# A change to a kernel

A Trainium2 kernel in raw Bass. Each change is traced through the code before it is run; then its result is given, and at the end why.

## The inputs

From the reference program:

~~~python
kernel_name = 'mk_conv_attn_hybrid_d4_conv_nchw512_r4_86cd5a'
~~~

The reference program's inputs, by name, type and shape:

~~~text
x: float32 [16, 128, 32, 32]
L0_conv_w_channel: float32 [1, 1, 5]
L0_conv_w_spatial: float32 [1, 2, 5, 5]
L0_conv_w_temporal: float32 [1, 1, 5]
L1_conv_w1: float32 [1, 3, 3, 3]
L1_conv_w2: float32 [1, 1, 3, 3]
L1_conv_fc1_w: float32 [8, 128]
L1_conv_fc2_w: float32 [128, 8]
L2_attn_Wq: float32 [128, 128]
L2_attn_Wk: float32 [128, 32]
L2_attn_Wv: float32 [128, 32]
L2_attn_Wo: float32 [128, 128]
L2_ffn_Wg: float32 [128, 8]
L2_ffn_bg: float32 [8]
L2_ffn_W1: float32 [8, 128, 512]
L2_ffn_b1: float32 [8, 512]
L2_ffn_W2: float32 [8, 256, 128]
L2_ffn_b2: float32 [8, 128]
L3_attn_wq_w: float32 [128, 128]
L3_attn_wq_b: float32 [128]
L3_attn_wk_w: float32 [128, 128]
L3_attn_wk_b: float32 [128]
L3_attn_wv_w: float32 [128, 128]
L3_attn_wv_b: float32 [128]
L3_attn_phazor_re: float32 [8, 16]
L3_attn_phazor_im: float32 [8, 16]
L3_attn_amplitude: float32 [8]
L3_attn_last_conv_re: float32 [8, 16, 16]
L3_attn_last_conv_im: float32 [8, 16, 16]
L3_ffn_Wg: float32 [128, 8]
L3_ffn_bg: float32 [8]
L3_ffn_W1: float32 [8, 128, 192]
L3_ffn_b1: float32 [8, 192]
L3_ffn_W2: float32 [8, 192, 128]
L3_ffn_b2: float32 [8, 128]
~~~

## The kernel

This version passes the check below. Parts that the changes do not touch are left out, as marked.

~~~python
from contextlib import ExitStack
import concourse.bass as bass
from concourse import mybir
F32 = mybir.dt.float32
BF16 = mybir.dt.bfloat16
U32 = mybir.dt.uint32
I32 = mybir.dt.int32
ALU = mybir.AluOpType
ACT = mybir.ActivationFunctionType
AX = mybir.AxisListType
P = 128
IMAGES = 16
C = 128
SIDE = 32
PX = SIDE * SIDE
TOK = IMAGES * PX
TILES = PX // P
HALF = 512
# ... lines 19 to 25 left out
def ds(at, n):
    return bass.ds(at, n)
def allocator(nc, ctx):
    semaphores = []
    def sb(name, shape, dt=F32):
        return ctx.enter_context(nc.sbuf_tensor(name, shape, dt))
    def ps(name, shape, dt=F32):
        return ctx.enter_context(nc.psum_tensor(name, shape, dt))
    def sem(name):
        semaphores.append(nc.alloc_semaphore(name))
        return semaphores[-1]
# ... lines 37 to 40 left out
    return sb, ps, sem
# ... lines 42 to 44 left out
TIME = 8
PER_STEP = IMAGES // TIME
TAPS = 5
EPS_G = 1e-5
CH_GROUP = 4
SQUEEZED = 8
def convolution_stage(nc, T, ident, slots_in, nothing, cleared, dram):
    with ExitStack() as ctx:
        sb, ps, sem = allocator(nc, ctx)
        X = sb("a_x", [P, IMAGES * PX])
# ... lines 55 to 61 stand in the diff
        both = sb("a_both", [P, 2, IMAGES])
        group = sb("a_group", [P, P])
        tmp = sb("a_tmp", [P, IMAGES])
        scale = sb("a_scale", [P, IMAGES])
        shift = sb("a_shift", [P, IMAGES])
        mhalf = sb("a_mhalf", [P, IMAGES])
        eps = sb("a_eps", [P, IMAGES])
# ... lines 69 to 77 stand in the diff
        w_ch = sb("a_w_ch", [P, TAPS])
        w_t = sb("a_w_t", [P, TAPS])
        w_sp = sb("a_w_sp", [2 * SIDE, TAPS * TAPS])
# ... lines 81 to 101 stand in the diff
        squeezed = sb("a_squeezed", [SQUEEZED, IMAGES])
        expo = sb("a_expo", [P, IMAGES])
        gate = sb("a_gate", [P, IMAGES])
# ... lines 105 to 112 stand in the diff
        step = sem("a_step")
        moments = sem("a_moments")
        grouped = sem("a_grouped")
        variance = sem("a_variance")
        scale_step = sem("a_scale_step")
# ... lines 118 to 123 stand in the diff
        maps_done = sem("a_maps_done")
        map_out = sem("a_map_out")
# ... lines 126 to 136 stand in the diff
        fc2_done = sem("a_fc2_done")
        exp_done = sem("a_exp_done")
        gated = sem("a_gated")
        flipped = sem("a_flipped")
        flip_used = sem("a_flip_used")
        passed = sem("a_passed")
        WEIGHTS = 7
        block = ctx.enter_context(nc.Block())
        @block.sync
        def _(sp):
            x_v = dram["x"].rearrange("(t i) c h w -> t c i (h w)", i=PER_STEP)
            for t in range(TIME):
                sp.dma_start(X[:, t * PER_STEP * PX:(t + 1) * PER_STEP * PX]
                             .rearrange("c (i p) -> c i p", p=PX), x_v[t]).then_inc(x_in[t], 16)
            sp.dma_start(w_ch[:], dram["L0_conv_w_channel"][0].broadcast_to([P, TAPS])).then_inc(weights_in, 16)
            sp.dma_start(w_t[:], dram["L0_conv_w_temporal"][0].broadcast_to([P, TAPS])).then_inc(weights_in, 16)
            w_sp_v = dram["L0_conv_w_spatial"].rearrange("a c h w -> a c (h w)")
            for c in range(2):
                sp.dma_start(w_sp[c * SIDE:(c + 1) * SIDE, :],
                             w_sp_v[:, c].broadcast_to([SIDE, TAPS * TAPS])).then_inc(weights_in, 16)
            sp.dma_start(w1[:], dram["L1_conv_w1"].rearrange("a c h w -> a (c h w)").broadcast_to([P, 27])
                         ).then_inc(weights_in, 16)
            sp.dma_start(w2[:], dram["L1_conv_w2"].rearrange("a c h w -> a (c h w)").broadcast_to([P, 9])
                         ).then_inc(weights_in, 16)
            with nc.allow_non_contiguous_dma("two small matrices, turned"):
                sp.dma_start(fc1[:], dram["L1_conv_fc1_w"].rearrange("r c -> c r")).then_inc(weights_in, 16)
                sp.dma_start(fc2[:], dram["L1_conv_fc2_w"].rearrange("c r -> r c")).then_inc(weights_in, 16)
            sp.wait_ge(maps_done, 2)
            sp.dma_start(map_dram.rearrange("m i (h p) -> (i h) m p", h=2), maps[:]).then_inc(map_out, 16)
            sp.wait_ge(map_out, 16)
            sp.wait_ge(const, 11)
# ... lines 168 to 173 stand in the diff
        @block.gpsimd
        def _(pool):
            steps = [0]
            def made(ins):
                steps[0] += 1
                ins.then_inc(const, 1)
                pool.wait_ge(const, steps[0])
            made(pool.memset(mhalf[:], -0.5))
            made(pool.memset(eps[:], EPS_G))
            made(pool.memset(zero[:], 0.0))
            made(pool.memset(ones[:], 1.0))
            made(pool.affine_select(out=near[:], in_=ones[:], compare_op=ALU.is_equal, fill=0.0, base=2,
                                    pattern=[[-1, TAPS], [-1, P]], channel_multiplier=1))
            for c in range(2):
                made(pool.affine_select(out=near_y[c * SIDE:(c + 1) * SIDE], in_=ones[c * SIDE:(c + 1) * SIDE, :, 0:SIDE],
                                        compare_op=ALU.is_equal, fill=0.0, base=2,
                                        pattern=[[-1, TAPS], [-1, SIDE]], channel_multiplier=1))
            made(pool.memset(group[:], 1.0 / CH_GROUP))
            gv = group[:].rearrange("p (g k) -> p g k", k=CH_GROUP)
            made(pool.affine_select(out=gv, in_=gv, compare_op=ALU.is_ge, fill=0.0, base=0,
                                    pattern=[[-CH_GROUP, P // CH_GROUP], [0, CH_GROUP]], channel_multiplier=1))
            made(pool.affine_select(out=gv, in_=gv, compare_op=ALU.is_ge, fill=0.0, base=CH_GROUP - 1,
                                    pattern=[[CH_GROUP, P // CH_GROUP], [0, CH_GROUP]], channel_multiplier=-1))
            made(pool.memset(rows[:], 0.0))
            made(pool.memset(times[:], 0.0))
# ... lines 199 to 218 stand in the diff
            def link(ins):
# ... lines 220 to 249 stand in the diff
                    for h in range(2):
                        last = nc.vector.bn_stats(stats[:, i, h], X[:, i * PX + h * HALF:i * PX + (h + 1) * HALF])
            link(last)
# ... lines 253 to 282 stand in the diff
                window = times[:, k:k + TIME, :].rearrange("c t b -> c (t b)")
                if k == 0:
                    link(nc.vector.tensor_scalar(temporal[:], window, w_t[:, 0:1], None, ALU.mult))
                else:
# ... lines 287 to 368 stand in the diff
            dve.wait_ge(exp_done, 1)
            link(nc.vector.tensor_scalar(expo[:], expo[:], 1.0, None, ALU.add))
            link(nc.vector.reciprocal(gate[:], expo[:]))
            link(nc.vector.tensor_tensor(scale[:], scale[:], gate[:], ALU.mult))
            link(nc.vector.tensor_scalar(scale[:], scale[:], 1.0, None, ALU.add))
            nc.vector.tensor_tensor(shift[:], shift[:], gate[:], ALU.mult).then_inc(gated, 1)
            dve.wait_ge(gated, 2)
# ... lines 376 to 384 stand in the diff
                    act.wait_ge(u_added, t - 1)
                for k in range(PER_STEP):
# ... lines 387 to 398 stand in the diff
            pe.wait_ge(const, 15)
            pe.wait_ge(moments, 1)
            nc.tensor.matmul(ps_small[:, 0:2 * IMAGES], group[:], both[:].rearrange("p a i -> p (a i)"),
                             start=True, stop=True).then_inc(grouped, 1)
            for n in range(2 * IMAGES):
                if n % (2 * PER_STEP) == 0:
                    pe.wait_ge(spiked, n // (2 * PER_STEP) + 1)
                last = nc.tensor.matmul(ps_maps[:], picks[:, 31 - n:63 - n],
                                        spikes[:, n * HALF:(n + 1) * HALF],
# ... lines 408 to 430 stand in the diff
            pe.wait_ge(pooled, 1)
            nc.tensor.matmul(ps_small[0:SQUEEZED, 128:128 + IMAGES], fc1[:], z2[:], start=True, stop=True
                             ).then_inc(fc1_done, 1)
            pe.wait_ge(relu_done, 1)
# ... lines 435 to 447 stand in the diff
GROUP = HEADS // KV
DK = 16
STACK = 6 * DK
SPLIT_Q = (0, 0, 1, 0, 1, 2)
SPLIT_K = (0, 1, 0, 2, 1, 0)
STEPS = KV * 2 * TILES
PROBS = 2
MAXES = GROUP * TILES
MAX_FROM = 12
# ... lines 457 to 466 left out
def attention_stage(nc, T, route, slots_in, ident, dram):
    with ExitStack() as ctx:
        sb, ps, sem = allocator(nc, ctx)
# ... lines 470 to 479 left out
        stats = [sb(f"b_stats{k}", [P, TILES, 6]) for k in range(2)]
        mv = [sb(f"b_mv{k}", [P, TILES, 2]) for k in range(2)]
        shift = [sb(f"b_shift{k}", [P, TILES]) for k in range(2)]
# ... lines 483 to 506 left out
        w1 = sb("b_w1", [P, TILES])
# ... lines 508 to 517 left out
        ps_s = ps("b_ps_s", [P, 2, HALF])
        ps_m = ps("b_ps_m", [P, 2, PX])
        ps_o = ps("b_ps_o", [P, HALF])
        ps_x = ps("b_ps_x", [P, HALF])
        q_dram = nc.dram_tensor("b_q_parts", [2, 3, P, PX], BF16, kind="Internal").ap()
        k_dram = nc.dram_tensor("b_k_parts", [2, 3, KV * DK, PX], BF16, kind="Internal").ap()
        m_dram = nc.dram_tensor("b_m_parts", [2, 3, HEADS * PX], BF16, kind="Internal").ap()
        loaded = sem("b_loaded")
        wo_loaded = sem("b_wo_loaded")
        const = sem("b_const")
# ... lines 528 to 587 left out
        def images(eng, body):
# ... lines 589 to 592 left out
            with eng.Fori(1, IMAGES // 2 - 2) as pair:
# ... lines 594 to 604 left out
        def max_units(n, s):
            prepare, steps = parts_of(n)[1:]
            if s >= MAX_FROM:
                if not prepare:
                    return []
                image, first, last = n + 1, s - MAX_FROM, s - MAX_FROM
# ... lines 611 to 616 left out
            else:
                image, first, last = n, STEPS + s - MAX_FROM, STEPS + s - MAX_FROM
# ... lines 619 to 670 left out
        def _(pool):
            pool.memset(wo[:], 0.0).then_inc(wo_zero, 1)
            pool.memset(mhalf[:], -0.5).then_inc(const, 1)
            pool.memset(eps[:], EPS_T).then_inc(const, 1)
            pool.memset(zero[:], 0.0).then_inc(const, 1)
            pool.memset(vs[:], 1.0).then_inc(const, 1)
            pool.wait_ge(const, 4)
            pool.memset(ks[STACK:P, :, :], 1.0).then_inc(const, 1)
            pool.wait_ge(const, 5)
            pool.iota(iota[:], [[1, E]], base=0, channel_multiplier=0,
                      allow_small_or_imprecise_dtypes=True).then_inc(const, 1)
            pool.iota(route["base"][:], [[REGION, E]], base=0, channel_multiplier=0,
                      allow_small_or_imprecise_dtypes=True).then_inc(const, 1)
            pool.memset(ones[:], 1.0).then_inc(const, 1)
            pool.memset(taken[:], 0.0).then_inc(const, 1)
            pool.memset(earlier[:], 0.0).then_inc(const, 1)
            pool.wait_ge(const, 10)
            pool.affine_select(out=tri[:], in_=ones[:], compare_op=ALU.is_ge, fill=0.0, base=-1,
                               pattern=[[1, P]], channel_multiplier=-1).then_inc(const, 1)
            def scales(m, k):
                wait_apart(pool, mv_done[k], m + 1, passed)
                positive(pool, xn_done[k], 2 * m)
                nc.gpsimd.tensor_tensor(rstd[k][:], mv[k][:, :, 1], eps[:], ALU.add).then_inc(rstd_done[k], 1)
# ... lines 694 to 696 left out
                nc.gpsimd.tensor_tensor(shift[k][:], mv[k][:, :, 0], rstd[k][:], ALU.mult).then_inc(rstd_done[k], 1)
                pool.wait_ge(rstd_done[k], 4 * m + 3)
                nc.gpsimd.tensor_tensor(shift[k][:], zero[:], shift[k][:], ALU.subtract).then_inc(rstd_done[k], 1)
# ... lines 700 to 714 left out
            def part_three(dst, rows, m, k, half):
# ... lines 716 to 718 left out
                nc.gpsimd.tensor_tensor(dst[:, 2, cols], rest[0:rows, half, :], dst[:, 1, cols],
                                        ALU.subtract).then_inc(part3_done, 1)
# ... lines 721 to 770 left out
            pool.wait_ge(const, 11)
# ... lines 772 to 774 left out
        def _(dve):
# ... lines 776 to 798 left out
            def reduce_unit(m, kv, u):
                dve.wait_ge(m_ready, (2 * m + kv) * MAXES + u + 1)
                nc.vector.tensor_reduce(maxes[:, kv, u:u + 1], ps_m[:, u % 2], AX.X, ALU.max).then_inc(m_free, 1)
# ... lines 802 to 823 left out
            def gate(n):
# ... lines 825 to 837 left out
                nc.vector.tensor_tensor(gap[:], top[:, :, 1], top[:, :, 0], ALU.subtract).then_inc(g_step, 1)
# ... lines 839 to 932 left out
        def _(act):
# ... lines 934 to 937 left out
            def part_one(dst, rows, m, k, half, n, name, scale):
                act.wait_ge(x_ready, use(n, name) + 1)
                positive(act, stacked, 192 * m)
                nc.scalar.activation(dst[:, 0, half * HALF:half * HALF + HALF], ps_x[0:rows, :], ACT.Copy,
                                     scale=scale).then_inc(part1_done, 1)
# ... lines 943 to 987 left out
        def _(pe):
# ... lines 989 to 1034 left out
            def use_x(n, name):
# ... lines 1036 to 1062 left out
                elif name == "rank":
                    fill(n, "rank")
                    pe.wait_ge(prefix_step, (TILES + 1) * n)
                    counted = ps_x[:, 0:(TILES + 1) * E]
# ... lines 1067 to 1112 left out
def experts_stage(nc, route, slots_in, slots_out, nothing, cleared, ident, W1, b1, W2, b2, gated):
# ... lines 1114 to 1121 left out
    RING_X, RING_W, RING_B, RING_A, RING_L = 4, 4, 4, 2, 3
    STORE_LAG = RING_X + 1
    with ExitStack() as ctx:
        sb, ps, sem = allocator(nc, ctx)
# ... lines 1126 to 1169 left out
        const = sem(pre + "_const")
# ... lines 1171 to 1260 left out
        def _(dve):
            tt, tsc = nc.vector.tensor_tensor, nc.vector.tensor_scalar
            count = [0]
            def link(ins):
                count[0] += 1
                ins.then_inc(plan, 1)
                dve.wait_ge(plan, count[0])
# ... lines 1268 to 1290 left out
            for e in range(E):
                raw = w_raw[:, e % RING_L]
# ... lines 1293 to 1350 left out
        def _(act):
            for e in range(E):
                raw = w_raw[:, e % RING_L]
# ... lines 1354 to 1367 left out
            def first(j, u):
# ... lines 1369 to 1465 left out
def mixture_stage(nc, T, xT_dram, gates, ident, nothing, W1, b1, W2, b2, gated, out=None):
# ... lines 1467 to 1481 left out
    with ExitStack() as ctx:
        sb, ps, sem = allocator(nc, ctx)
# ... lines 1484 to 1497 left out
        spread = sb(pre + "_spread", [P, n_gates, P], F32R)
# ... lines 1499 to 1533 left out
        weighed = sem(pre + "_weighed")
# ... lines 1535 to 1648 left out
        def _(dve):
            steps = [0]
            def link(ins):
                steps[0] += 1
                ins.then_inc(set_up, 1)
                dve.wait_ge(set_up, steps[0])
# ... lines 1655 to 1662 left out
            def make_rows():
# ... lines 1664 to 1674 left out
                def wide(e, n):
# ... lines 1676 to 1679 left out
                else:
                    for u in range(n_units):
                        pair, i = u // 3, u % 3
# ... lines 1683 to 1738 left out
            def body(image, k):
                first = isinstance(image, int) and image == 0 and k == 0
# ... lines 1741 to 1774 left out
        def _(act):
# ... lines 1776 to 1800 left out
            def body(image, k):
                b = number(image, k)
                first = isinstance(image, int) and image == 0 and k == 0
# ... lines 1804 to 1834 left out
        def _(pe):
# ... lines 1836 to 1885 left out
            def body(image, k):
                first = isinstance(image, int) and image == 0 and k == 0
# ... lines 1888 to 1910 left out
HD = 8
# ... lines 1912 to 1921 left out
def decay_stage(nc, T, route, slots_out, xT_dram, gates, ident, dram):
    with ExitStack() as ctx:
        sb, ps, sem = allocator(nc, ctx)
# ... lines 1925 to 1934 left out
        signs = sb("d_signs", [P, P])
# ... lines 1936 to 1952 left out
        factor = sb("d_factor", [P, HD, P])
# ... lines 1954 to 1973 left out
        stats = [sb(f"d_stats{k}", [P, TILES, 6]) for k in range(2)]
        mv = [sb(f"d_mv{k}", [P, TILES, 2]) for k in range(2)]
        rstd = [sb(f"d_rstd{k}", [P, TILES]) for k in range(2)]
        shift = [sb(f"d_shift{k}", [P, TILES]) for k in range(2)]
        xn = [sb(f"d_xn{k}", [P, PX]) for k in range(2)]
        xT = [sb(f"d_xT{k}", [P, PX]) for k in range(2)]
        raw = sb("d_raw", [P, 2, HALF])
# ... lines 1981 to 1994 left out
        w1 = sb("d_w1", [P, TILES])
        w2 = sb("d_w2", [P, TILES])
# ... lines 1997 to 2007 left out
        const = sem("d_const")
# ... lines 2009 to 2051 left out
        def uses(n):
            finish, prepare, _ = parts_of(n)
            fills = (FIN3 if finish else {}) | (PREP3 if prepare else {})
            if isinstance(n, int) and n < 1:
                first = 0 if n < 0 else len(PREP3)
            elif isinstance(n, int) and n == IMAGES:
                first = (n - 2) * USES3 + 2 * len(PREP3) + len(FIN3)
            else:
                first = (n - 1) * USES3 + 2 * len(PREP3)
            return first, fills
        def use(n, name):
            first, fills = uses(n)
            return first + sorted(fills, key=fills.get).index(name)
        def fills_before(n, a, c):
            first, fills = uses(n)
# ... lines 2067 to 2119 left out
        def _(pool):
# ... lines 2121 to 2133 left out
            def made(ins):
                count[0] += 1
                ins.then_inc(const, 1)
                pool.wait_ge(const, count[0])
# ... lines 2138 to 2205 left out
        def _(dve):
            count = [0]
            def link(ins):
                count[0] += 1
                ins.then_inc(step, 1)
                dve.wait_ge(step, count[0])
# ... lines 2212 to 2315 left out
            def masked(w, c, g):
# ... lines 2317 to 2444 left out
        def _(act):
# ... lines 2446 to 2455 left out
            def normalise(m, k, half):
# ... lines 2457 to 2459 left out
                for j in range(half * TILES // 2, (half + 1) * TILES // 2):
                    nc.scalar.activation(xn[k][:, j * P:(j + 1) * P], T[:, ds(m * PX + j * P, P)], ACT.Identity,
                                         scale=rstd[k][:, j:j + 1], bias=shift[k][:, j:j + 1],
# ... lines 2463 to 2642 left out
        sb, _, sem = allocator(nc, ctx)
        T = sb("tokens", [P, TOK])
        ident = sb("ident", [P, P])
# ... lines 2646 to 2679 left out
def kernel(**inputs):
# ... lines 2681 to 2686 left out
    for name in _INS:
        a = _np.ascontiguousarray(inputs[name])
        arrays[f"in_{name}_dram"] = a
        dram[name] = nc.dram_tensor(f"in_{name}_dram", a.shape, _mybir.dt.from_np(a.dtype), kind="ExternalInput").ap()
# ... lines 2691 to 2697 left out
~~~

## The check

Each version is built for the chip and then run in the instruction-level simulator with its race detector on. The run must end, and the outputs must be finite and agree with the reference within bounds. A version can fail by a data race, a semaphore race, a deadlock, NaN or inf, wrong values, a read of memory that it has not written, or a refusal by the build. The simulator fills memory that was never written with NaN and refuses most reads of bytes that still belong to an earlier tile.

## Change 1, to the kernel above

~~~diff
--- before.py
+++ after.py
@@ -55,7 +55,6 @@
         spikes = sb("a_spikes", [P, IMAGES * PX], BF16)
         u = sb("a_u", [P, PER_STEP * PX])
         xh = T[:, 0:2 * PER_STEP * PX].rearrange("p (k x) -> p k x", k=2)
-        strips = T[:, 2 * PER_STEP * PX:2 * PER_STEP * PX + IMAGES * SIDE * 4]
         wide = T[:, TOK // 2:TOK // 2 + P * TAPS].rearrange("p (o k) -> p o k", k=TAPS)
         stats = sb("a_stats", [P, IMAGES, 2, 6])
         mv = sb("a_mv", [P, IMAGES, 2])
@@ -69,9 +68,11 @@
         zero = sb("a_zero", [P, IMAGES])
         counts = sb("a_counts", [P, IMAGES])
         average = sb("a_average", [P, IMAGES])
+        squares = sb("a_squares", [P, IMAGES])
+        junk = sb("a_junk", [P, PX], BF16)
         picks = sb("a_picks", [P, 63], BF16)
-        maps = sb("a_maps", [2 * IMAGES, 2, HALF])
-        rows = sb("a_rows", [2 * SIDE, IMAGES, SIDE + TAPS - 1])
+        maps = sb("a_maps", [2 * IMAGES, 2, HALF], BF16)
+        rows = sb("a_rows", [2 * SIDE, IMAGES, SIDE + TAPS - 1], BF16)
         ones = sb("a_ones", [P, TAPS, P])
         near = sb("a_near", [P, TAPS, P])
         near_y = sb("a_near_y", [2 * SIDE, TAPS, SIDE])
@@ -81,21 +82,30 @@
         wide_y = sb("a_wide_y", [2 * SIDE, TAPS, SIDE, TAPS])
         band_ch = sb("a_band_ch", [P, P])
         band_sp = sb("a_band_sp", [2 * SIDE, TAPS, SIDE])
+        band_rest = sb("a_band_rest", [2 * SIDE, TAPS, SIDE])
+        band_cut = sb("a_band_cut", [2 * SIDE, 3, TAPS, SIDE], BF16)
         mean_all = sb("a_mean_all", [P, P])
         times = sb("a_times", [P, TIME + TAPS - 1, PER_STEP])
         temporal = sb("a_temporal", [P, IMAGES])
         factor = sb("a_factor", [P, IMAGES])
-        sp_att = sb("a_sp_att", [SIDE, HALF])
-        product = sb("a_product", [P, 2, HALF])
-        kept = sb("a_kept", [P, 2, HALF])
+        above = sb("a_above", [P, IMAGES])
+        signs = sb("a_signs", [P, IMAGES])
+        sign_diag = sb("a_sign_diag", [P, IMAGES, P], BF16)
+        row_above = sb("a_row_above", [SIDE, HALF])
+        row_signs = sb("a_row_signs", [SIDE, HALF], BF16)
+        sign_maps = sb("a_sign_maps", [P, PX], BF16)
+        three = sb("a_three", [P, P], BF16)
         y4s = sb("a_y4s", [P, IMAGES, 16])
-        pyr = sb("a_pyr", [P, 3, 16, IMAGES])
-        y2h = sb("a_y2h", [P, 4, 2, IMAGES])
-        y2 = sb("a_y2", [P, 2, 2, IMAGES])
-        y1h = sb("a_y1h", [P, 2, IMAGES])
+        weighed = sb("a_weighed", [P, IMAGES, 16])
+        taps = sb("a_taps", [P, 3, 4, 4])
+        halves = sb("a_halves", [P, 4, 2])
+        quarters = sb("a_quarters", [P, 2, 2])
+        whole = sb("a_whole", [P, 1])
+        folded = sb("a_folded", [P, 4, 4])
+        folded_sum = sb("a_folded_sum", [P, 1])
+        raw = sb("a_raw", [P, IMAGES])
         w1 = sb("a_w1", [P, 27])
         w2 = sb("a_w2", [P, 9])
-        z1 = sb("a_z1", [P, 4, IMAGES])
         z2 = sb("a_z2", [P, IMAGES])
         fc1 = sb("a_fc1", [P, SQUEEZED])
         fc2 = sb("a_fc2", [SQUEEZED, P])
@@ -105,8 +115,9 @@
         ps_small = ps("a_ps_small", [P, HALF])
         ps_maps = ps("a_ps_maps", [2 * IMAGES, HALF])
         ps_rows = ps("a_ps_rows", [SIDE, HALF])
-        ps_big = ps("a_ps_big", [P, 2, HALF])
-        map_dram = nc.dram_tensor("a_map", [2, IMAGES, PX], F32, kind="Internal").ap()
+        ps_big = ps("a_ps_big", [P, 2, 2, HALF])
+        map_dram = nc.dram_tensor("a_map", [2, IMAGES, PX], BF16, kind="Internal").ap()
+        sign_dram = nc.dram_tensor("a_sign", [IMAGES, PX], BF16, kind="Internal").ap()
         x_in = [sem(f"a_x_in{t}") for t in range(TIME)]
         weights_in = sem("a_weights_in")
         const = sem("a_const")
@@ -118,6 +129,7 @@
         xh_done = sem("a_xh_done")
         u_added = sem("a_u_added")
         spiked = sem("a_spiked")
+        counted = sem("a_counted")
         averaged = sem("a_averaged")
         att_sums = sem("a_att_sums")
         summed = sem("a_summed")
@@ -126,11 +138,17 @@
         rows_in = sem("a_rows_in")
         bands = sem("a_bands")
         rows_conv = sem("a_rows_conv")
-        sp_done = sem("a_sp_done")
-        spread = sem("a_spread")
-        spread_used = sem("a_spread_used")
-        kept_done = sem("a_kept_done")
+        band_cuts = sem("a_band_cuts")
+        signs_done = sem("a_signs_done")
+        signs_turned = sem("a_signs_turned")
+        diag_done = sem("a_diag_done")
+        row_signs_done = sem("a_row_signs_done")
+        signs_out = sem("a_signs_out")
+        signs_in = sem("a_signs_in")
+        masked = sem("a_masked")
         x_added = sem("a_x_added")
+        squared = sem("a_squared")
+        x_scaled = sem("a_x_scaled")
         pooled = sem("a_pooled")
         fc1_done = sem("a_fc1_done")
         relu_done = sem("a_relu_done")
@@ -168,6 +186,12 @@
             for m in range(2):
                 sp.dma_start(rows[m * SIDE:(m + 1) * SIDE, :, 2:2 + SIDE],
                              map_dram[m].rearrange("i (y x) -> y i x", x=SIDE)).then_inc(rows_in, 16)
+            sp.wait_ge(row_signs_done, 1)
+            sp.dma_start(sign_dram.rearrange("i (y x) -> y i x", x=SIDE),
+                         row_signs[:].rearrange("y (i x) -> y i x", x=SIDE)).then_inc(signs_out, 16)
+            sp.wait_ge(signs_out, 16)
+            sp.wait_ge(const, 17)
+            sp.dma_start(sign_maps[0:IMAGES], sign_dram).then_inc(signs_in, 16)
             sp.dma_start(slots_in[E * REGION:].rearrange("(p b t) c -> p b (t c)", p=P, b=SPARE_BLOCKS),
                          nothing[:].rearrange("p (a n) -> p a n", a=1).broadcast_to([P, SPARE_BLOCKS, SLOTS])
                          ).then_inc(cleared, 16)
@@ -199,20 +223,27 @@
             made(pool.memset(picks[:], 0.0))
             made(pool.memset(picks[:, 31:32], 1.0))
             made(pool.memset(mean_all[:], 1.0 / C))
-            for norm in range(2):
+            made(pool.memset(sign_maps[:], 0.0))
+            made(pool.memset(sign_diag[:], 0.0))
+            made(pool.memset(taps[:], 0.0))
+            made(nc.gpsimd.tensor_scalar(three[:], ident[:], 3.0, None, ALU.mult))
+            def inverse_root(norm):
                 pool.wait_ge(variance, norm + 1)
                 nc.gpsimd.tensor_tensor(tmp[:], tmp[:], eps[:], ALU.add).then_inc(scale_step, 1)
                 pool.wait_ge(scale_step, 2 * norm + 1)
                 nc.gpsimd.tensor_tensor(scale[:], tmp[:], mhalf[:], ALU.pow).then_inc(scale_step, 1)
-                if norm == 0:
-                    x_v = X[:].rearrange("c (i y x) -> c i (y x)", i=IMAGES, x=SIDE)
-                    with pool.Fori(0, SIDE // 2) as pair:
-                        for k in range(2):
-                            y = 2 * pair + k
-                            pool.wait_ge(kept_done, y + 1)
-                            xs = x_v[:, :, ds(y * SIDE, SIDE)]
-                            nc.gpsimd.tensor_tensor(xs, xs, kept[:, k].rearrange("c (i x) -> c i x", x=SIDE),
-                                                    ALU.add).then_inc(x_added, 1)
+            inverse_root(0)
+            pool.wait_ge(bands, 1)
+            nc.gpsimd.tensor_copy(band_cut[:, 0], band_sp[:]).then_inc(band_cuts, 1)
+            pool.wait_ge(band_cuts, 1)
+            nc.gpsimd.tensor_tensor(band_rest[:], band_sp[:], band_cut[:, 0], ALU.subtract).then_inc(band_cuts, 1)
+            pool.wait_ge(band_cuts, 2)
+            nc.gpsimd.tensor_copy(band_cut[:, 1], band_rest[:]).then_inc(band_cuts, 1)
+            pool.wait_ge(band_cuts, 3)
+            nc.gpsimd.tensor_tensor(band_rest[:], band_rest[:], band_cut[:, 1], ALU.subtract).then_inc(band_cuts, 1)
+            pool.wait_ge(band_cuts, 4)
+            nc.gpsimd.tensor_copy(band_cut[:, 2], band_rest[:]).then_inc(band_cuts, 1)
+            inverse_root(1)
         @block.vector
         def _(dve):
             count = [0]
@@ -220,30 +251,15 @@
                 count[0] += 1
                 ins.then_inc(step, 1)
                 dve.wait_ge(step, count[0])
-            def norm_scales(norm):
-                link(nc.vector.tensor_copy(both[:, 0], mv[:, :, 0]))
-                link(nc.vector.tensor_tensor(both[:, 1], mv[:, :, 0], mv[:, :, 0], ALU.mult))
-                nc.vector.tensor_tensor(both[:, 1], both[:, 1], mv[:, :, 1], ALU.add).then_inc(moments, 1)
+            def group_moments(norm):
                 dve.wait_ge(grouped, norm + 1)
                 link(nc.vector.tensor_copy(shift[:], ps_small[:, 0:IMAGES]))
                 link(nc.vector.tensor_tensor(tmp[:], shift[:], shift[:], ALU.mult))
                 nc.vector.tensor_tensor(tmp[:], ps_small[:, IMAGES:2 * IMAGES], tmp[:], ALU.subtract
                                         ).then_inc(variance, 1)
+            def scale_and_shift(norm):
                 dve.wait_ge(scale_step, 2 * norm + 2)
                 link(nc.vector.scalar_tensor_tensor(shift[:], shift[:], -1.0, scale[:], ALU.mult, ALU.mult))
-            dve.wait_ge(weights_in, 16 * (WEIGHTS + 1))
-            dve.wait_ge(const, 15)
-            link(nc.vector.tensor_tensor(
-                wide, near[:].rearrange("p k o -> p o k"),
-                w_ch[:].rearrange("p (a k) -> p a k", a=1).broadcast_to([P, P, TAPS]), ALU.mult))
-            link(nc.vector.tensor_reduce(band_ch[:], wide, AX.X, ALU.add))
-            w_v = w_sp[:].rearrange("p (dy dx) -> p dx dy", dx=TAPS)
-            for dx in range(TAPS):
-                last = nc.vector.tensor_tensor(
-                    wide_y[:, dx], near_y[:].rearrange("p k o -> p o k"),
-                    w_v[:, dx:dx + 1, :].broadcast_to([2 * SIDE, SIDE, TAPS]), ALU.mult)
-            link(last)
-            nc.vector.tensor_reduce(band_sp[:], wide_y[:], AX.X, ALU.add).then_inc(bands, 1)
             for t in range(TIME):
                 dve.wait_ge(x_in[t], 16)
                 for i in range(t * PER_STEP, (t + 1) * PER_STEP):
@@ -253,30 +269,50 @@
             for i in range(IMAGES):
                 last = nc.vector.bn_aggr(mv[:, i], stats[:, i])
             link(last)
-            norm_scales(0)
+            link(nc.vector.tensor_copy(both[:, 0], mv[:, :, 0]))
+            link(nc.vector.tensor_tensor(both[:, 1], mv[:, :, 0], mv[:, :, 0], ALU.mult))
+            nc.vector.tensor_tensor(both[:, 1], both[:, 1], mv[:, :, 1], ALU.add).then_inc(moments, 1)
+            group_moments(0)
+            dve.wait_ge(weights_in, 16 * (WEIGHTS + 1))
+            link(nc.vector.tensor_tensor(
+                wide, near[:].rearrange("p k o -> p o k"),
+                w_ch[:].rearrange("p (a k) -> p a k", a=1).broadcast_to([P, P, TAPS]), ALU.mult))
+            nc.vector.tensor_reduce(band_ch[:], wide, AX.X, ALU.add).then_inc(bands, 1)
+            scale_and_shift(0)
             nc.vector.tensor_copy(gate[:], scale[:]).then_inc(gated, 1)
+            w_v = w_sp[:].rearrange("p (dy dx) -> p dx dy", dx=TAPS)
+            for dx in range(TAPS):
+                last = nc.vector.tensor_tensor(
+                    wide_y[:, dx], near_y[:].rearrange("p k o -> p o k"),
+                    w_v[:, dx:dx + 1, :].broadcast_to([2 * SIDE, SIDE, TAPS]), ALU.mult)
+            link(last)
+            nc.vector.tensor_reduce(band_sp[:], wide_y[:], AX.X, ALU.add).then_inc(bands, 1)
             for t in range(TIME):
                 dve.wait_ge(xh_done, PER_STEP * (t + 1))
                 if t == 0:
                     nc.vector.tensor_copy(u[:], xh[:, 0]).then_inc(u_added, 1)
                 else:
-                    nc.vector.scalar_tensor_tensor(u[:], u[:], 0.5, xh[:, t % 2], ALU.mult, ALU.add
+                    nc.vector.scalar_tensor_tensor(u[:], u[:], -0.5, xh[:, t % 2], ALU.mult, ALU.add
                                                    ).then_inc(u_added, 1)
                 dve.wait_ge(u_added, t + 1)
-                for k in range(PER_STEP):
-                    i = t * PER_STEP + k
-                    last = nc.vector.tensor_scalar(spikes[:, i * PX:(i + 1) * PX], u[:, k * PX:(k + 1) * PX],
-                                                   1.0, 0.0, ALU.is_gt, ALU.add, accum_out=counts[:, i:i + 1])
-                last.then_inc(spiked, 1)
-                dve.wait_ge(spiked, t + 1)
                 if t < TIME - 1:
-                    link(nc.vector.tensor_tensor(
-                        u[:], u[:], spikes[:, t * PER_STEP * PX:(t + 1) * PER_STEP * PX], ALU.subtract))
+                    nc.vector.tensor_scalar(spikes[:, t * PER_STEP * PX:(t + 1) * PER_STEP * PX], u[:],
+                                            1.0, None, ALU.is_gt).then_inc(spiked, 1)
+                    link(nc.vector.scalar_tensor_tensor(u[:], u[:], 1.0, u[:], ALU.is_gt, ALU.subtract))
+                else:
+                    for k in range(PER_STEP):
+                        i = t * PER_STEP + k
+                        last = nc.vector.tensor_scalar(spikes[:, i * PX:(i + 1) * PX], u[:, k * PX:(k + 1) * PX],
+                                                       1.0, 0.0, ALU.is_gt, ALU.add, accum_out=counts[:, i:i + 1])
+                    last.then_inc(spiked, 1)
+            dve.wait_ge(spiked, TIME)
+            dve.wait_ge(counted, (TIME - 1) * PER_STEP)
             nc.vector.tensor_scalar(average[:], counts[:], 1.0 / PX, None, ALU.mult).then_inc(averaged, 1)
             dve.wait_ge(summed, 1)
             nc.vector.tensor_scalar(maps[:, 0], ps_maps[:], 1.0 / C, None, ALU.mult).then_inc(maps_done, 1)
             nc.vector.tensor_scalar(maps[:, 1], ps_maps[:], 0.5, None, ALU.is_gt).then_inc(maps_done, 1)
             dve.wait_ge(att_sums, 1)
+            dve.wait_ge(const, 19)
             link(nc.vector.tensor_copy(times[:, 2:2 + TIME, :],
                                        ps_small[:, 64:64 + IMAGES].rearrange("c (t b) -> c t b", b=PER_STEP)))
             for k in range(TAPS):
@@ -287,82 +323,67 @@
                     link(nc.vector.scalar_tensor_tensor(temporal[:], window, w_t[:, k:k + 1], temporal[:],
                                                         ALU.mult, ALU.add))
             link(nc.vector.tensor_tensor(factor[:], temporal[:], ps_small[:, 96:96 + IMAGES], ALU.mult))
+            link(nc.vector.tensor_scalar(above[:], factor[:], 0.0, None, ALU.is_gt))
+            nc.vector.scalar_tensor_tensor(signs[:], factor[:], 0.0, above[:], ALU.is_lt, ALU.subtract
+                                           ).then_inc(signs_done, 1)
+            dve.wait_ge(signs_turned, 1)
+            nc.vector.tensor_tensor(
+                sign_diag[0:IMAGES],
+                ps_small[0:IMAGES, 256:256 + P].rearrange("i (a c) -> i a c", a=1).broadcast_to([IMAGES, IMAGES, P]),
+                ident[0:IMAGES, 0:IMAGES].rearrange("i (j a) -> i j a", a=1).broadcast_to([IMAGES, IMAGES, P]),
+                ALU.mult).then_inc(diag_done, 1)
             dve.wait_ge(rows_conv, 1)
-            nc.vector.tensor_copy(sp_att[:], ps_rows[:]).then_inc(sp_done, 1)
-            s_v = spikes[:].rearrange("c (i p) -> c i p", i=IMAGES)
-            f_v = factor[:].rearrange("c (i a) -> c i a", a=1).broadcast_to([P, IMAGES, SIDE])
-            def keep_row(y, k, first):
-                if not first:
-                    dve.wait_ge(kept_done, y - 1)
-                dve.wait_ge(spread, y + 1)
-                nc.vector.tensor_tensor(product[:, k].rearrange("c (i x) -> c i x", x=SIDE),
-                                        ps_big[:, k].rearrange("c (i x) -> c i x", x=SIDE), f_v,
-                                        ALU.mult).then_inc(spread_used, 1)
-                if not first:
-                    dve.wait_ge(x_added, y - 1)
-                dve.wait_ge(spread_used, y + 1)
-                nc.vector.scalar_tensor_tensor(kept[:, k].rearrange("c (i x) -> c i x", x=SIDE),
-                                               product[:, k].rearrange("c (i x) -> c i x", x=SIDE), 0.0,
-                                               s_v[:, :, ds(y * SIDE, SIDE)], ALU.is_ge, ALU.mult
-                                               ).then_inc(kept_done, 1)
+            link(nc.vector.tensor_scalar(row_above[:], ps_rows[:], 0.0, None, ALU.is_gt))
+            nc.vector.scalar_tensor_tensor(row_signs[:], ps_rows[:], 0.0, row_above[:], ALU.is_lt, ALU.subtract
+                                           ).then_inc(row_signs_done, 1)
+            first = w1[:].rearrange("p (m y x) -> p m y x", y=3, x=3)
             for y in range(2):
-                keep_row(y, y, True)
-            with dve.Fori(1, SIDE // 2) as pair:
-                for k in range(2):
-                    keep_row(2 * pair + k, k, False)
-            dve.wait_ge(x_added, SIDE)
-            with dve.Fori(0, IMAGES) as i:
-                for h in range(2):
-                    nc.vector.bn_stats(stats[:, ds(i, 1), h].rearrange("c a s -> c (a s)"),
-                                       X[:, ds(i * PX + h * HALF, HALF)])
-            link(nc.vector.tensor_reduce(strips, X[:].rearrange("c (s e) -> c s e", e=8), AX.X, ALU.add))
-            for i in range(IMAGES):
-                last = nc.vector.bn_aggr(mv[:, i], stats[:, i])
+                for x in range(2):
+                    n = 3 * (1 + y) + 1 + x
+                    for k in range(3):
+                        at = taps[:, :, y + k, x:x + 3]
+                        last = nc.vector.scalar_tensor_tensor(at, first[:, :, k], w2[:, n:n + 1], at,
+                                                              ALU.mult, ALU.add)
+                    link(last)
+            nc.vector.tensor_reduce(whole[:], taps[:, 0].rearrange("p y x -> p (y x)"), AX.X, ALU.add)
+            link(nc.vector.tensor_reduce(halves[:], taps[:, 1].rearrange("p y (b x) -> p y b x", x=2), AX.X, ALU.add))
+            link(nc.vector.tensor_tensor(quarters[:], halves[:, 0:4:2], halves[:, 1:4:2], ALU.add))
+            link(nc.vector.tensor_scalar(whole[:], whole[:], 1.0 / 16, None, ALU.mult))
+            for y in range(2):
+                for x in range(2):
+                    last = nc.vector.scalar_tensor_tensor(folded[:, y:4:2, x:4:2], quarters[:], 0.25,
+                                                          taps[:, 2, y:4:2, x:4:2], ALU.mult, ALU.add)
             link(last)
-            sv = strips.rearrange("c (i b y x) -> c (i b) x y", b=4, y=8, x=4)
-            link(nc.vector.tensor_reduce(y4s[:].rearrange("c i (b x) -> c (i b) x", x=4), sv, AX.X, ALU.add))
-            norm_scales(1)
-            sc = scale[:].rearrange("c (a i) -> c a i", a=1).broadcast_to([P, 16, IMAGES])
-            sh = shift[:].rearrange("c (a i) -> c a i", a=1).broadcast_to([P, 16, IMAGES])
-            link(nc.vector.scalar_tensor_tensor(pyr[:, 2], y4s[:].rearrange("c i q -> c q i"), 1.0 / 64, sc,
-                                                ALU.mult, ALU.mult))
-            link(nc.vector.tensor_tensor(pyr[:, 2], pyr[:, 2], sh, ALU.add))
-            cells = pyr[:, 2].rearrange("c (y x) i -> c y x i", x=4)
-            for x in range(2):
-                last = nc.vector.tensor_tensor(y2h[:, :, x], cells[:, :, 2 * x], cells[:, :, 2 * x + 1], ALU.add)
-            link(last)
-            for y in range(2):
-                last = nc.vector.tensor_tensor(y2[:, y], y2h[:, 2 * y], y2h[:, 2 * y + 1], ALU.add)
-            link(last)
-            link(nc.vector.tensor_tensor(y1h[:], y2[:, 0], y2[:, 1], ALU.add))
-            link(nc.vector.tensor_tensor(tmp[:], y1h[:, 0], y1h[:, 1], ALU.add))
-            link(nc.vector.tensor_scalar(pyr[:, 0], tmp[:].rearrange("c (a i) -> c a i", a=1)
-                                         .broadcast_to([P, 16, IMAGES]), 1.0 / 16, None, ALU.mult))
-            twos = pyr[:, 1].rearrange("c (y x) i -> c y x i", x=4)
-            for y in range(4):
-                for x in range(2):
-                    last = nc.vector.tensor_scalar(
-                        twos[:, y, 2 * x:2 * x + 2],
-                        y2[:, y // 2, x:x + 1].broadcast_to([P, 2, IMAGES]), 0.25, None, ALU.mult)
-            link(last)
-            z_v = z1[:].rearrange("c (y x) i -> c y (x i)", x=2)
-            for n in range(27):
-                m, a, b = n // 9, n // 3 % 3, n % 3
-                window = (pyr[:, m].rearrange("c (y x) i -> c y (x i)", x=4)
-                          [:, a:a + 2, b * IMAGES:(b + 2) * IMAGES])
-                if n == 0:
-                    link(nc.vector.tensor_scalar(z_v, window, w1[:, 0:1], None, ALU.mult))
-                else:
-                    link(nc.vector.scalar_tensor_tensor(z_v, window, w1[:, n:n + 1], z_v, ALU.mult, ALU.add))
-            for n in range(4):
-                w = w2[:, 3 * (1 + n // 2) + 1 + n % 2:][:, 0:1]
-                if n == 0:
-                    ins = nc.vector.tensor_scalar(z2[:], z1[:, 0], w, None, ALU.mult)
-                else:
-                    ins = nc.vector.scalar_tensor_tensor(z2[:], z1[:, n], w, z2[:], ALU.mult, ALU.add)
-                if n < 3:
-                    link(ins)
-            ins.then_inc(pooled, 1)
+            link(nc.vector.tensor_scalar(folded[:], folded[:], whole[:, 0:1], None, ALU.add))
+            link(nc.vector.tensor_reduce(folded_sum[:], folded[:].rearrange("p y x -> p (y x)"), AX.X, ALU.add))
+            link(nc.vector.tensor_scalar(folded[:], folded[:], 1.0 / 64, None, ALU.mult))
+            def add_kept(i):
+                dve.wait_ge(masked, i + 1)
+                xs = X[:, i * PX:(i + 1) * PX]
+                nc.vector.scalar_tensor_tensor(xs, ps_big[:, i % 2].rearrange("c h x -> c (h x)"), 2.5, xs,
+                                               ALU.is_ge, ALU.add).then_inc(x_added, 1)
+            def cell_sums(i):
+                dve.wait_ge(x_added, i + 1)
+                cells = X[:, i * PX:(i + 1) * PX].rearrange("c (b y x e) -> c b x y e", b=4, y=8, x=4)
+                return nc.vector.tensor_reduce(y4s[:, i].rearrange("c (b x) -> c b x", b=4), cells, AX.XY, ALU.add)
+            add_kept(0)
+            for i in range(1, IMAGES):
+                add_kept(i)
+                cell_sums(i - 1)
+            link(cell_sums(IMAGES - 1))
+            link(nc.vector.tensor_reduce(tmp[:], y4s[:], AX.X, ALU.add))
+            nc.vector.tensor_scalar(both[:, 0], tmp[:], 1.0 / PX, None, ALU.mult)
+            dve.wait_ge(squared, IMAGES)
+            nc.vector.tensor_scalar(both[:, 1], squares[:], 1.0 / PX, None, ALU.mult).then_inc(moments, 1)
+            group_moments(1)
+            link(nc.vector.tensor_tensor(
+                weighed[:], y4s[:],
+                folded[:].rearrange("p (a y) x -> p a (y x)", a=1).broadcast_to([P, IMAGES, 16]), ALU.mult))
+            link(nc.vector.tensor_reduce(raw[:], weighed[:], AX.X, ALU.add))
+            scale_and_shift(1)
+            link(nc.vector.tensor_tensor(raw[:], raw[:], scale[:], ALU.mult))
+            nc.vector.scalar_tensor_tensor(z2[:], shift[:], folded_sum[:, 0:1], raw[:], ALU.mult, ALU.add
+                                           ).then_inc(pooled, 1)
             dve.wait_ge(fc1_done, 1)
             nc.vector.tensor_scalar(squeezed[:], ps_small[0:SQUEEZED, 128:128 + IMAGES], 0.0, None, ALU.max
                                     ).then_inc(relu_done, 1)
@@ -376,9 +397,14 @@
             with dve.Fori(0, IMAGES) as i:
                 xs = X[:, ds(i * PX, PX)]
                 nc.vector.tensor_scalar(xs, xs, scale[:, ds(i, 1)], shift[:, ds(i, 1)], ALU.mult, ALU.add
-                                        ).then_inc(kept_done, 1)
+                                        ).then_inc(x_scaled, 1)
         @block.scalar
         def _(act):
+            def count_spikes(t):
+                act.wait_ge(spiked, t + 1)
+                for i in range(t * PER_STEP, (t + 1) * PER_STEP):
+                    nc.scalar.activation(junk[:], spikes[:, i * PX:(i + 1) * PX], ACT.Copy,
+                                         accum_out=counts[:, i:i + 1]).then_inc(counted, 1)
             act.wait_ge(gated, 1)
             for t in range(TIME):
                 if t >= 2:
@@ -387,12 +413,19 @@
                     i = t * PER_STEP + k
                     nc.scalar.activation(xh[:, t % 2, k * PX:(k + 1) * PX], X[:, i * PX:(i + 1) * PX], ACT.Identity,
                                          scale=scale[:, i:i + 1], bias=shift[:, i:i + 1]).then_inc(xh_done, 1)
+                if t >= 2:
+                    count_spikes(t - 2)
+            count_spikes(TIME - 2)
+            for i in range(IMAGES):
+                act.wait_ge(x_added, i + 1)
+                nc.scalar.activation(junk[:], X[:, i * PX:(i + 1) * PX], ACT.Square,
+                                     accum_out=squares[:, i:i + 1]).then_inc(squared, 1)
             act.wait_ge(fc2_done, 1)
             nc.scalar.activation(expo[:], ps_small[:, 160:160 + IMAGES], ACT.Exp, scale=-1.0).then_inc(exp_done, 1)
             with act.Fori(0, IMAGES) as i:
                 for h in range(2):
                     act.wait_ge(flipped, 2 * i + h + 1)
-                    nc.scalar.activation(T[:, ds(i * PX + h * HALF, HALF)], ps_big[:, h], ACT.Copy
+                    nc.scalar.activation(T[:, ds(i * PX + h * HALF, HALF)], ps_big[:, 0, h], ACT.Copy
                                          ).then_inc(flip_used, 1)
         @block.tensor
         def _(pe):
@@ -408,23 +441,32 @@
                                         start=(n == 0), stop=(n == 2 * IMAGES - 1))
             last.then_inc(summed, 1)
             pe.wait_ge(averaged, 1)
-            pe.wait_ge(bands, 1)
+            pe.wait_ge(bands, 2)
             nc.tensor.matmul(ps_small[:, 64:64 + IMAGES], mean_all[:], average[:], start=True, stop=True)
             nc.tensor.matmul(ps_small[:, 96:96 + IMAGES], band_ch[:], average[:], start=True, stop=True
                              ).then_inc(att_sums, 1)
+            pe.wait_ge(signs_done, 1)
+            nc.tensor.matmul(ps_small[0:IMAGES, 256:256 + P], signs[:], ident[:], start=True, stop=True
+                             ).then_inc(signs_turned, 1)
+            pe.wait_ge(band_cuts, 5)
             pe.wait_ge(rows_in, 32)
-            for dx in range(TAPS):
-                last = nc.tensor.matmul(ps_rows[:], band_sp[:, dx], rows[:, :, dx:dx + SIDE],
-                                        start=(dx == 0), stop=(dx == TAPS - 1))
+            for n in range(3 * TAPS):
+                dx = n // 3
+                last = nc.tensor.matmul(ps_rows[:], band_cut[:, n % 3, dx], rows[:, :, dx:dx + SIDE],
+                                        start=(n == 0), stop=(n == 3 * TAPS - 1))
             last.then_inc(rows_conv, 1)
-            pe.wait_ge(sp_done, 1)
-            def spread_row(y):
-                nc.tensor.matmul(ps_big[:, y % 2], ident[0:SIDE, y:y + 1].broadcast_to([SIDE, P]), sp_att[:],
-                                 start=True, stop=True).then_inc(spread, 1)
-            for y in range(SIDE):
-                if y >= 2:
-                    pe.wait_ge(spread_used, y - 1)
-                spread_row(y)
+            pe.wait_ge(const, 19)
+            pe.wait_ge(diag_done, 1)
+            pe.wait_ge(signs_in, 16)
+            for i in range(IMAGES):
+                if i >= 2:
+                    pe.wait_ge(x_added, i - 1)
+                for h in range(2):
+                    at = i * PX + h * HALF
+                    nc.tensor.matmul(ps_big[:, i % 2, h], three[:], spikes[:, at:at + HALF], start=True, stop=False)
+                    last = nc.tensor.matmul(ps_big[:, i % 2, h], sign_diag[:, i], sign_maps[:, h * HALF:(h + 1) * HALF],
+                                            start=False, stop=True)
+                last.then_inc(masked, 1)
             pe.wait_ge(moments, 2)
             nc.tensor.matmul(ps_small[:, 0:2 * IMAGES], group[:], both[:].rearrange("p a i -> p (a i)"),
                              start=True, stop=True).then_inc(grouped, 1)
@@ -435,13 +477,15 @@
             nc.tensor.matmul(ps_small[:, 160:160 + IMAGES], fc2[:], squeezed[:], start=True, stop=True
                              ).then_inc(fc2_done, 1)
             for i in range(IMAGES):
-                pe.wait_ge(kept_done, SIDE + i + 1)
+                if i == 0:
+                    pe.wait_ge(x_added, IMAGES)
+                pe.wait_ge(x_scaled, i + 1)
                 for h in range(2):
                     if i:
                         pe.wait_ge(flip_used, 2 * i + h - 1)
                     for j in range(4):
                         c = i * PX + h * HALF + j * P
-                        last = nc.tensor.transpose(ps_big[:, h, j * P:(j + 1) * P], X[:, c:c + P], ident[:])
+                        last = nc.tensor.transpose(ps_big[:, 0, h, j * P:(j + 1) * P], X[:, c:c + P], ident[:])
                     last.then_inc(flipped, 1)
 HEADS = 8
 KV = 2
~~~

### Trace

1. Hunks in order.
- Hunk 1: `strips` (a view of T) goes.
- Hunk 2: `squares` and `junk` are added; `maps` and `rows` become BF16.
- Hunk 3: `band_rest`, `band_cut`, the sign buffers, `three`, `taps` and the folded-weight buffers replace `sp_att`, `product`, `kept` and the pyramid buffers.
- Hunk 4: `ps_big` grows to [P, 2, 2, HALF]; `map_dram` becomes BF16; `sign_dram` is new.
- Hunks 5 and 6: semaphores `counted`, `band_cuts`, `signs_*`, `diag_done`, `row_signs_done`, `masked`, `squared`, `x_scaled`.
- Hunk 7: SP stores the row signs and loads `sign_maps`.
- Hunk 8: Pool makes four more constants, two inverse roots and a three-way cut of `band_sp`.
- Hunks 9 to 11: DVE reorders the bands, the spike recurrence, the masks and the pooling.
- Hunks 12 and 13: ACT counts spikes and squares X.
- Hunks 14 and 15: PE multiplies cuts and masks, and transposes into `ps_big[:, 0]`.

2. PSUM. `ps_small`, `ps_maps` and `ps_rows` take one bank each. `ps_big` takes 2*2*512*4 = 8192 bytes, four banks. The total is seven of eight, so it fits.

3. Constants. Is `const` still counted right? mhalf, eps, zero, ones give 4; near 5; near_y 7; group 8; two selects 10; rows 11; times 12; picks 14; mean_all 15. Then sign_maps 16, sign_diag 17, taps 18, three 19. SP waits for 17 before `sign_maps[0:IMAGES]`, which covers 16. DVE waits for 19 before `times`, `sign_diag` and `taps`. PE waits for 19 before `three`. The removed `dve.wait_ge(const, 15)` guarded `near`; DVE now passes `grouped` 1 first, and PE raises that only after `pe.wait_ge(const, 15)`. `near_y` is covered the same way. The lines that write `ident` are left out, so nothing is claimed about them.

4. Spike recurrence. After a step u becomes (u > 1) - u, which is minus the reset potential. The next line forms -0.5 times that plus xh, equal to the old 0.5*(u - spike) + xh. At t=0 `u_added` 1 precedes both readers of u, and `link` holds the next rewrite. At t=7 the old form with `accum_out` runs. `spiked` ends at 8, and PE asks for at most 31//4 + 1 = 8.

5. ACT counting. At t=2 ACT waits for `u_added` 1, writes xh slot 0, then counts step 0 behind `spiked` 1. At t=7 it counts step 5, and afterwards step 6. That makes 14 increments, matching `(TIME - 1) * PER_STEP`. DVE at t needs only `xh_done` 2(t+1), issued before the count that waits on spikes of t-2, so no cycle forms. Columns 14 and 15 of `counts` come from DVE. `junk` is rewritten by ACT alone and nobody reads it; the Trainium skill's TensorE page describes that queue as strict FIFO.

6. BF16 maps. A map value is k/128 with k at most 128, exact in eight significant bits; the other map is 0 or 1. `maps`, `map_dram` and `rows` share the dtype, so the SP copies do not cast. Three BF16 parts of a band hold about 24 bits, so precision is kept if the parts are cut from finished data.

7. The cut of `band_sp`. Who increments `bands`, and when? DVE first issues `nc.vector.tensor_reduce(band_ch[:], wide, AX.X, ALU.add).then_inc(bands, 1)`, so `bands` is 1 once **band_ch** exists. DVE then runs `scale_and_shift(0)`, which waits for `scale_step` 2, copies `gate`, issues five multiplies into `wide_y`, passes a `link`, and only then issues `nc.vector.tensor_reduce(band_sp[:], wide_y[:], AX.X, ALU.add).then_inc(bands, 1)`, making it 2.
Pool runs `inverse_root(0)`, whose `variance` 1 was raised before the `band_ch` work, then `pool.wait_ge(bands, 1)` and `nc.gpsimd.tensor_copy(band_cut[:, 0], band_sp[:])`. The value 1 says nothing about `band_sp`.

8. Does another wait close that gap? Pool's earlier waits are its own `const`, `variance` 1 and its own `scale_step` 1. All precede the `band_sp` reduction. In the other direction, DVE's `scale_step` 2 is raised by Pool before the copy, so it does not order the copy before the reduction either. PE waits for `bands` 2, but Pool never waits on PE here. `band_cut[:, 0]` is read from `band_sp` while DVE's write is unordered with it. The second Pool instruction, `band_rest = band_sp - band_cut[:, 0]`, waits only for `band_cuts` 1 and has the same exposure.

9. Timing. When `band_ch` completes, Pool has probably finished its two 16-column operations and starts the copy at once, while DVE still has seven instructions before the reduction. The copy would then read bytes nobody has written, which hold NaN in the simulator. The race exists on every schedule; the NaN depends on how fast Pool is.

10. Sign masks. `signs` is (f < 0) - (f > 0), minus the sign, and `row_signs` likewise, so their product is the sign of the old product. `ps_big` receives 3*spike + product, and `>= 2.5` keeps 3 and 4 and rejects 2, 1, 0 and -1. Each `ps_big[:, i % 2, h]` is its own bank with start then accumulate. `sign_diag` row j is nonzero only at image j, and rows above 15 are zero. Image 2 reuses slot 0 after `x_added` 1, and image 15 reuses slot 1 after `x_added` 14, both right.

11. Shared `ps_small`. The signs matmul waits for `signs_done`, after DVE's linked reads of columns 64 and 96. DVE's read of columns 256 to 383 waits for `signs_turned`. The next PE write there waits for `moments` 2, later in DVE's order. No two engines meet in the bank.

12. Pooling. For one (y, x), the three k values touch different rows of `taps`, and `link` separates the windows that overlap. `cell_sums(i)` waits for `x_added` i+1. DVE waits for `squared` 16 before going on to scale X. The transposes wait for `x_added` 16 and `x_scaled` i+1. These close.

13. Ranking. The certain fault is the wait on `bands` 1 in front of reads of `band_sp`, one increment short of its producer: an unordered Pool read against a DVE write. The unwritten bytes, and NaN carried through `rows_conv`, are other faces of the same fault. With the race detector on, the forecast is a data race on `band_sp`.

Verdict before the run: it fails with a data race (chance of passing: 3 in 100).

### Result

The version read memory that it had not written, or went out of bounds.

~~~text
RuntimeError: Attempt to read data for sbuf tensor a_band_sp (id: 37) accessed memory that's uninitialized
~~~

## Why change 1 failed

Another version passed the same check. Against the failing version:

~~~diff
--- before.py
+++ after.py
@@ -69,7 +69,7 @@
         counts = sb("a_counts", [P, IMAGES])
         average = sb("a_average", [P, IMAGES])
         squares = sb("a_squares", [P, IMAGES])
-        junk = sb("a_junk", [P, PX], BF16)
+        junk = sb("a_junk", [P, 2, PX], BF16)
         picks = sb("a_picks", [P, 63], BF16)
         maps = sb("a_maps", [2 * IMAGES, 2, HALF], BF16)
         rows = sb("a_rows", [2 * SIDE, IMAGES, SIDE + TAPS - 1], BF16)
@@ -233,7 +233,7 @@
                 pool.wait_ge(scale_step, 2 * norm + 1)
                 nc.gpsimd.tensor_tensor(scale[:], tmp[:], mhalf[:], ALU.pow).then_inc(scale_step, 1)
             inverse_root(0)
-            pool.wait_ge(bands, 1)
+            pool.wait_ge(bands, 2)
             nc.gpsimd.tensor_copy(band_cut[:, 0], band_sp[:]).then_inc(band_cuts, 1)
             pool.wait_ge(band_cuts, 1)
             nc.gpsimd.tensor_tensor(band_rest[:], band_sp[:], band_cut[:, 0], ALU.subtract).then_inc(band_cuts, 1)
@@ -403,7 +403,9 @@
             def count_spikes(t):
                 act.wait_ge(spiked, t + 1)
                 for i in range(t * PER_STEP, (t + 1) * PER_STEP):
-                    nc.scalar.activation(junk[:], spikes[:, i * PX:(i + 1) * PX], ACT.Copy,
+                    if i >= 2:
+                        act.wait_ge(counted, i - 1)
+                    nc.scalar.activation(junk[:, i % 2], spikes[:, i * PX:(i + 1) * PX], ACT.Copy,
                                          accum_out=counts[:, i:i + 1]).then_inc(counted, 1)
             act.wait_ge(gated, 1)
             for t in range(TIME):
@@ -418,7 +420,11 @@
             count_spikes(TIME - 2)
             for i in range(IMAGES):
                 act.wait_ge(x_added, i + 1)
-                nc.scalar.activation(junk[:], X[:, i * PX:(i + 1) * PX], ACT.Square,
+                if i < 2:
+                    act.wait_ge(counted, (TIME - 2) * PER_STEP + i + 1)
+                else:
+                    act.wait_ge(squared, i - 1)
+                nc.scalar.activation(junk[:, i % 2], X[:, i * PX:(i + 1) * PX], ACT.Square,
                                      accum_out=squares[:, i:i + 1]).then_inc(squared, 1)
             act.wait_ge(fc2_done, 1)
             nc.scalar.activation(expo[:], ps_small[:, 160:160 + IMAGES], ACT.Exp, scale=-1.0).then_inc(exp_done, 1)
~~~

The message names `a_band_sp`. In the failing version `bands` is raised twice: first by `nc.vector.tensor_reduce(band_ch[:], wide, AX.X, ALU.add).then_inc(bands, 1)`, and only later by the reduction that writes `band_sp`. Pool waits with `pool.wait_ge(bands, 1)` and then issues `nc.gpsimd.tensor_copy(band_cut[:, 0], band_sp[:])`.

The value 1 is reached before `scale_and_shift(0)`. That function waits for `scale_step` 2, which Pool's `ALU.pow` instruction raises. After it DVE still has the shift, the `gate` copy and five multiplies into `wide_y` before the reduction. Pool's copy needs only its own pow and `bands` 1, and both are ahead of those seven instructions, so it reads bytes that nobody has written. The message does not name the instruction, but only Pool's copy and its subtract read `band_sp`, and the copy comes first.

The repair's `pool.wait_ge(bands, 2)` removes the fault and cures it: 2 is reached only when the `band_sp` reduction completes.

The rule comes from the code: a count reached by increments of instructions ahead of the producer does not cover the producer. The Trainium skill's architecture page says engines run in parallel and synchronise only through semaphores. A chip would therefore cut stale bytes into the spatial bands, which is harm (not run on a chip).

The trace in hindsight. Steps 7 and 8 found the cause; step 13 chose the wrong label. It ranked the race above the unwritten read, and step 9 said "the NaN depends on how fast Pool is". The printed order answers that: DVE cannot pass `dve.wait_ge(scale_step, 2 * norm + 2)` until Pool's pow completes, and seven DVE instructions then precede the reduction, while Pool's copy needs only that pow and the `band_ch` reduction, which DVE issues before the seven. The first thing met is a refused read, not NaN carried through `rows_conv`.

Step 5 also closed a point on weak ground. It let successive ACT writes of `junk[:]` stand on "strict FIFO". No wait on the completion of the `junk` write before it separated the two of one `count_spikes` call, or one square from the next. The passing version gives `junk` two halves and waits on `counted` and `squared` before each reuse. Whether the checker would have reported the single `junk` was not run.

To carry over. When a change reuses one semaphore for two products and reorders them, recount which increment each waiter's number stands for. If the producer is still several instructions behind a signal that the reader itself sent, forecast a read of unwritten memory when nothing wrote the buffer before.
